# A change to a kernel

A Trainium2 kernel in raw Bass. Each change is traced through the code before it is run; then its result is given, and at the end why.

## The inputs

From the reference program:

~~~python
kernel_name = 'mk_metaformer_d2_conv_nhwc512_r4_b62b75'
~~~

The reference program's inputs, by name, type and shape:

~~~text
x: float32 [2, 16, 64, 128]
L0_conv_pos_bias: float32 [8, 64, 7]
L0_conv_W_qkv: float32 [128, 384]
L0_conv_W_out: float32 [128, 128]
L0_ffn_gate_w: float32 [8, 128]
L0_ffn_gate_b: float32 [8]
L0_ffn_sw1: float32 [2, 512, 128]
L0_ffn_sb1: float32 [2, 512]
L0_ffn_sw2: float32 [2, 128, 512]
L0_ffn_sb2: float32 [2, 128]
L0_ffn_rw1: float32 [8, 512, 128]
L0_ffn_rb1: float32 [8, 512]
L0_ffn_rw2: float32 [8, 128, 512]
L0_ffn_rb2: float32 [8, 128]
L1_conv_mask: float32 [1, 16, 1, 64, 64]
L1_conv_Wq: float32 [128, 128]
L1_conv_bq: float32 [128]
L1_conv_Wk: float32 [128, 128]
L1_conv_bk: float32 [128]
L1_conv_Wv: float32 [128, 128]
L1_conv_bv: float32 [128]
L1_conv_Wp: float32 [128, 128]
L1_conv_bp: float32 [128]
L1_conv_pos_bias: float32 [8, 64, 64]
L1_ffn_gate_w: float32 [8, 128]
L1_ffn_base_w1: float32 [8, 256, 128]
L1_ffn_spline_w1: float32 [8, 256, 128, 8]
L1_ffn_scaler_w1: float32 [8, 256, 128]
L1_ffn_base_w2: float32 [8, 256, 128]
L1_ffn_spline_w2: float32 [8, 256, 128, 8]
L1_ffn_scaler_w2: float32 [8, 256, 128]
L1_ffn_base_w3: float32 [8, 128, 256]
L1_ffn_spline_w3: float32 [8, 128, 256, 8]
L1_ffn_scaler_w3: float32 [8, 128, 256]
~~~

## The kernel

This version passes the check below. Parts that the changes do not touch are left out, as marked.

~~~python
from contextlib import ExitStack
import concourse.bass as bass
import numpy as np
from concourse import mybir
F32 = mybir.dt.float32
U32 = mybir.dt.uint32
I32 = mybir.dt.int32
ACT = mybir.ActivationFunctionType
ALU = mybir.AluOpType
X = mybir.AxisListType.X
P = 128
TOKENS = 2048
TILES = TOKENS // P
GROUP = 4
TURNS = TILES // GROUP
HEADS = 8
DK = 16
PAIRS = HEADS // 2
BLK = 64
NEIGH = 3
FAR = -1.0e30
WINDOWS = 16
EXPERTS = 8
# ... lines 24 to 30 left out
FEAT = BASES + 1
# ... lines 32 to 36 left out
CHOICES = 2
SLOT_TILES = CHOICES * TOKENS // P + EXPERTS - 1
SLOTS = SLOT_TILES * P
KNOTS_PER_UNIT = 2.5
# ... lines 41 to 47 stand in the diff
C_LANE = C_TILE + SLOT_TILES
C_END = C_LANE + 1
class Count:
    def __init__(self, sem, per_turn, credit=0):
        self.sem, self.per_turn, self.credit = sem, per_turn, credit
    def give_credit(self, eng):
# ... lines 54 to 59 stand in the diff
    def after(self, ins):
        ins.then_inc(self.sem, 1)
        self.done += 1
        self.eng.wait_ge(self.sem, self.turn * self.per_turn + self.done if self.per_turn else self.done)
def layer_norm_stats(sb, sem, tag, x_sb, eps):
    stats = sb(f"{tag}_stats", [P, TILES, 6])
    moments = sb(f"{tag}_moments", [P, TILES, 2])
    dev = sb(f"{tag}_dev", [P, TILES])
    rstd = sb(f"{tag}_rstd", [P, TILES])
    s_stats, s_mom, s_dev, s_rstd = (sem(f"{tag}_{n}") for n in ("s_stats", "s_mom", "s_dev", "s_rstd"))
    def vector(eng):
        for t in range(TILES):
            eng.bn_stats(stats[:, t, :], x_sb[:, t, :]).then_inc(s_stats, 1)
        for t in range(TILES):
            eng.wait_ge(s_stats, t + 1)
            eng.bn_aggr(moments[:, t, :], stats[:, t, :]).then_inc(s_mom, 1)
        eng.wait_ge(s_mom, TILES)
        eng.tensor_scalar(dev[:, :], moments[:, :, 1], eps, None, ALU.add).then_inc(s_mom, 1)
        eng.wait_ge(s_dev, 1)
        eng.reciprocal(rstd[:, :], dev[:, :]).then_inc(s_rstd, 1)
        eng.wait_ge(s_rstd, 1)
    def scalar(eng):
# ... lines 82 to 329 stand in the diff
    level = sb(f"{tag}_level", shape)
    rank = sb(f"{tag}_rank", [P, TILES, EXPERTS])
    other = scores.unsqueeze(2).to_broadcast(shape)
    own = scores.unsqueeze(3).to_broadcast(shape)
    first = earlier.rearrange("p (a b) -> p a b", b=EXPERTS).unsqueeze(1).to_broadcast(shape)
    eng.tensor_tensor(above[:, :, :, :], other, own, ALU.is_gt)
    chain.after(eng.tensor_tensor(level[:, :, :, :], other, own, ALU.is_equal))
    chain.after(eng.tensor_tensor(level[:, :, :, :], level[:, :, :, :], first, ALU.mult))
# ... lines 338 to 344 stand in the diff
            return own.enter_context(nc.sbuf_tensor(f"f0_{name}", shape, dt))
        def ps(name, shape):
            return own.enter_context(nc.psum_tensor(f"f0_{name}", shape, F32))
        def sem(name):
            return ctx.enter_context(nc.semaphore(f"f0_{name}"))
        ALL = EXPERTS + SHARED
        moments, rstd, stats_vector, stats_scalar = layer_norm_stats(sb, sem, "ln", x_sb, 1e-5)
        xn = sb("xn", [P, TILES, P])
        nT = sb("nT", [P, TILES, P])
        gate = sb("gate", [P, 2 * EXPERTS])
        b2 = sb("b2", [ALL, P])
        probs = sb("probs", [P, TILES, EXPERTS])
        top = sb("top", [P, TILES])
        mix = sb("mix", [P, TILES, ALL])
# ... lines 359 to 367 left out
        STEPS = 2 * TURNS
        s_small = sem("s_small")
        s_w = [Count(sem(f"s_w{i}"), 16) for i in range(2)]
        normed = sem("normed")
        turned = sem("turned")
        turned_out = sem("turned_out")
# ... lines 374 to 376 left out
        mixed = sem("mixed")
# ... lines 378 to 381 left out
        up = Count(sem("up"), STEPS * CH0)
        acted = Count(sem("acted"), STEPS * CH0, credit=4)
        down = Count(sem("down"), STEPS, credit=TURNS + 1)
        added = Count(sem("added"), STEPS * GROUP, credit=2 * GROUP)
        cols = Count(sem("cols"), 2)
        s_chain = sem("chain")
        with nc.Block() as block:
            @block.sync
# ... lines 390 to 395 stand in the diff
                        eng.dma_start(wt[a][:, :], d["experts0"][bass.ds(2 * i + a, 1), :, :])\
                           .then_inc(s_w[a].sem, 16)
            @block.tensor
            def _(eng):
                acted.give_credit(eng)
                added.give_credit(eng)
                eng.wait_ge(s_small, 32)
                for g in range(TURNS):
                    if g >= 1:
                        eng.wait_ge(turned_out, g)
                    for t in range(GROUP):
                        eng.wait_ge(normed, g * GROUP + t + 1)
                        mm = eng.transpose(ps_t[:, t, :], xn[:, g * GROUP + t, :], ident)
                    mm.then_inc(turned, 1)
                eng.wait_ge(turned_out, TURNS)
                for t in range(TILES):
                    mm = eng.matmul(ps_g[:, t, :], nT[:, t, :], gate[:, 0:EXPERTS], start=True, stop=True)
                mm.then_inc(gated, 1)
                eng.wait_ge(mixed, 1)
                for g in range(TURNS):
# ... lines 416 to 419 left out
                    mm.then_inc(mixT_mm, 1)
# ... lines 421 to 536 left out
    gate = sem("gate")
# ... lines 538 to 542 left out
        shape = [P, PAIRS, 2, BLK]
# ... lines 544 to 574 left out
def route(nc, ctx, x_sb, consts, d, slots_dram, place, lots, shares):
    ident = consts[:, C_ID:C_ID + P]
    with ExitStack() as own:
        def sb(name, shape, dt=F32):
            return own.enter_context(nc.sbuf_tensor(f"rt_{name}", shape, dt))
        def ps(name, shape):
            return own.enter_context(nc.psum_tensor(f"rt_{name}", shape, F32))
        def sem(name):
            return ctx.enter_context(nc.semaphore(f"rt_{name}"))
        moments, rstd, stats_vector, stats_scalar = layer_norm_stats(sb, sem, "ln", x_sb, 1e-5)
        wide = [P, TILES, EXPERTS]
        xn = sb("xn", [P, TILES, P])
        nT = sb("nT", [P, TILES, P])
        gate = sb("gate", [P, EXPERTS])
# ... lines 589 to 594 left out
        total = sb("total", wide)
# ... lines 596 to 598 left out
        before = sb("before", [P, EXPERTS, EXPERTS])
# ... lines 600 to 607 left out
        normed = sem("normed")
        turned = sem("turned")
        turned_out = sem("turned_out")
# ... lines 611 to 613 left out
        s_gap = sem("s_gap")
# ... lines 615 to 617 left out
        s_chain = sem("chain")
        with nc.Block() as block:
# ... lines 620 to 651 left out
            def _(eng):
# ... lines 653 to 693 left out
                for k in range(CHOICES):
                    chain.after(eng.tensor_tensor(picked[:, :, :], choice[k][:, :, :], base[:, :, :], ALU.mult))
                    chain.after(eng.tensor_reduce(total[:, :, k], picked[:, :, :], X, ALU.add))
                    eng.tensor_copy(place[k][:, :], total[:, :, k]).then_inc(placed, 1)
                shape = [P, SLOT_TILES, EXPERTS]
                chain.after(eng.tensor_tensor(begun[:, :, :], start[:, :].unsqueeze(1).to_broadcast(shape),
                                              starts.unsqueeze(2).to_broadcast(shape), ALU.is_le))
                chain.after(eng.tensor_reduce(owner[:, :], begun[:, :, :], X, ALU.add))
                chain.after(eng.tensor_scalar(owner[:, :], owner[:, :], float(P), consts[:, C_LANE:C_LANE + 1],
                                              ALU.mult, ALU.add))
                chain.after(eng.tensor_scalar(lots[:, :], owner[:, :], -float(P), None, ALU.add))
                eng.wait_ge(s_exp, 1)
                chain.after(eng.tensor_scalar(value[0][:, :], value[1][:, :], 1.0, None, ALU.add))
                chain.after(eng.reciprocal(shares[0][:, :], value[0][:, :]))
                chain.after(eng.tensor_tensor(shares[1][:, :], value[1][:, :], shares[0][:, :], ALU.mult))
            @block.gpsimd
            def _(eng):
                eng.wait_ge(placed, CHOICES)
                for k in range(CHOICES):
                    for t in range(TILES):
                        eng.indirect_dma_start(
# ... lines 715 to 728 stand in the diff
    def give_credit(self, eng):
        for s in self.sems:
            eng.sem_inc(s, self.credit)
    def of(self, n):
        return self.sems[n % 2]
    def wait(self, eng, turn, n):
        eng.wait_ge(self.sems[n % 2], turn * 16 + (16 * (n // 2 + 1) + self.credit))
def spline_experts(nc, ctx, ident, slots_dram, y_dram, w12_dram, w3_dram, lots):
    with ExitStack() as own:
        def sb(name, shape, dt=F32):
            return own.enter_context(nc.sbuf_tensor(f"kan_{name}", shape, dt))
        def ps(name, shape):
            return own.enter_context(nc.psum_tensor(f"kan_{name}", shape, F32))
        def sem(name):
            return ctx.enter_context(nc.semaphore(f"kan_{name}"))
        def pair(name, credit=0):
            return ArrivalCount(sem(name + "0"), sem(name + "1"), credit)
# ... lines 746 to 755 left out
            def __init__(self, tag, n, ahead):
                self.t = [sb(f"{tag}t{i}", [P, BASES, n]) for i in range(ahead)] * (3 - ahead)
                self.f = [sb(f"{tag}f{i}", [P, BASES, n]) for i in range(ahead)] * (3 - ahead)
                self.s = [sb(f"{tag}s{i}", [P, n]) for i in range(2)]
                self.near = sb(tag + "near", [P, BASES, n])
                self.far = sb(tag + "far", [P, BASES, n])
                self.turned = TileCount(sem(tag + "turned"))
                self.dist = TileCount(sem(tag + "dist"))
                self.near_square = TileCount(sem(tag + "near_square"))
                self.far_square = TileCount(sem(tag + "far_square"))
                self.near_cube = TileCount(sem(tag + "near_cube"))
                self.far_cube = TileCount(sem(tag + "far_cube"))
                self.near_part = TileCount(sem(tag + "near_part"))
                self.silu = TileCount(sem(tag + "silu"))
                self.ready = TileCount(sem(tag + "ready"))
                self.used = TileCount(sem(tag + "used"))
        px, ph = Part("x", P, 2), Part("h", FF1, 1)
        ps_x = [ps(f"ps_x{i}", [P, P]) for i in range(2)]
# ... lines 774 to 779 left out
        gate = sem("gate")
# ... lines 781 to 798 left out
        with nc.Block() as block:
# ... lines 800 to 846 left out
                def step(turn, n):
                    fetch_x(turn, n + 4)
                    fetch12(turn, n + 2)
                    fetch3(turn, n + 1)
                    store(turn, n - 1)
# ... lines 852 to 856 left out
            def _(eng):
# ... lines 858 to 860 left out
                def turn_x(turn, n):
                    if exists(turn, n):
                        in_x.wait(eng, turn, n)
                        px.silu.wait(eng, turn, n - 2)
                        px.dist.wait(eng, turn, n - 2)
                        eng.transpose(ps_x[n % 2][:, :], slot_x[n % 2][:, :], ident).then_inc(px.turned.sem, 1)
                def layers12(turn, n):
                    if exists(turn, n):
# ... lines 869 to 877 left out
                        mm.then_inc(px.used.sem, 1)
                def turn_h(turn, n):
                    h_ok.wait(eng, turn, n)
                    u_ok.wait(eng, turn, n - 1)
                    ph.silu.wait(eng, turn, n - 1)
                    for k in range(CH1):
                        mm = eng.transpose(ps_ht[:, k, :], h[:, k * P:(k + 1) * P], ident)
                    mm.then_inc(ph.turned.sem, 1)
                def layer3(turn, n):
                    if exists(turn, n):
# ... lines 888 to 891 left out
                        for k in range(CH1):
                            for c in range(FEAT):
                                cols = slice(k * P, (k + 1) * P)
                                lhs = ph.f[n % 2][:, c, cols] if c < BASES else ph.s[n % 2][:, cols]
                                at = (k * FEAT + c) * P
                                mm = eng.matmul(ps_y[:, :], lhs, w3[n % 2][:, at:at + P],
                                                start=(k + c == 0), stop=(k == CH1 - 1 and c == BASES))
                        mm.then_inc(ph.used.sem, 1)
                turn_x(0, 0)
                turn_x(0, 1)
                layers12(0, 0)
# ... lines 903 to 910 stand in the diff
            @block.scalar
            def _(eng):
                px.near_cube.give_credit(eng)
# ... lines 914 to 922 left out
                def distances_x(turn, n):
                    if exists(turn, n):
                        px.turned.wait(eng, turn, n)
# ... lines 926 to 930 left out
                        ins.then_inc(px.dist.sem, 1)
                def silu_x(turn, n):
                    if exists(turn, n):
                        px.turned.wait(eng, turn, n)
                        px.used.wait(eng, turn, n - 2)
                        eng.activation(px.s[n % 2][:, :], ps_x[n % 2][:, :], ACT.Silu).then_inc(px.silu.sem, 1)
# ... lines 937 to 973 left out
                def step(turn, n):
                    half(turn, n)
                    take_h(turn, n)
                    near_part(px, turn, n + 2)
                    distances_x(turn, n + 3)
                    near_square(ph, turn, n)
                    far_square(ph, turn, n)
                    store(turn, n - 1)
                    near_part(ph, turn, n)
                    silu_x(turn, n + 2)
                    near_square(px, turn, n + 3)
                    far_square(px, turn, n + 3)
# ... lines 986 to 1036 left out
                def step(turn, n):
                    product(turn, n)
                    near_cube(px, turn, n + 2)
                    distances_h(turn, n)
                    far_cube(px, turn, n + 2)
                    bases(px, turn, n + 2, 2)
                    near_cube(ph, turn, n)
                    far_cube(ph, turn, n)
                    bases(ph, turn, n, 1)
                tiles(eng, step)
def combine(nc, ctx, x_sb, y_dram, place, shares, out):
    with ExitStack() as own:
        y = [own.enter_context(nc.sbuf_tensor(f"y{k}", [P, TILES, P], F32)) for k in range(CHOICES)]
        fetched = [ctx.enter_context(nc.semaphore(f"fetched{g}")) for g in range(TURNS)]
        added = ctx.enter_context(nc.semaphore("y_added"))
        stored = ctx.enter_context(nc.semaphore("stored"))
        out_v = out.rearrange("(t p) c -> p t c", p=P)
        with nc.Block() as block:
# ... lines 1055 to 1063 left out
            def _(eng):
                for t in range(TILES):
                    if t % GROUP == 0:
                        eng.wait_ge(fetched[t // GROUP], 16 * CHOICES * GROUP)
                    for k in range(CHOICES):
                        if k:
                            eng.wait_ge(added, CHOICES * t + k)
                        eng.scalar_tensor_tensor(x_sb[:, t, :], y[k][:, t, :], shares[k][:, t:t + 1],
                                                 x_sb[:, t, :], ALU.mult, ALU.add).then_inc(added, 1)
            @block.sync
            def _(eng):
                for g in range(TURNS):
                    at = slice(g * GROUP, (g + 1) * GROUP)
                    eng.wait_ge(added, CHOICES * GROUP * (g + 1))
                    eng.dma_start(out_v[:, at, :], x_sb[:, at, :]).then_inc(stored, 16)
                eng.wait_ge(stored, 16 * TURNS)
def build(nc, d, out, stop=9):
    with ExitStack() as ctx:
        def sb(name, shape, dt=F32):
            return ctx.enter_context(nc.sbuf_tensor(name, shape, dt))
        def sem(name):
            return ctx.enter_context(nc.semaphore(name))
# ... lines 1086 to 1097 stand in the diff
            filled = sem("filled")
            def load0(eng):
                eng.dma_start(x_sb[:, :, :], d["x"].rearrange("(t p) c -> p t c", p=P)).then_inc(s_x, 16)
                eng.dma_start(consts[:, :], d["consts"]).then_inc(s_c, 16)
                eng.dma_start(w0_sb[:, :], d["w0"]).then_inc(s_w0, 16)
                eng.dma_start(bias0[:, :, :], d["bias0"]).then_inc(s_w0, 16)
                eng.dma_start(pads0[:, :, :], d["pads0"]).then_inc(s_w0, 16)
            def arrived0(eng):
                eng.wait_ge(s_x, 16)
                eng.wait_ge(s_c, 16)
                eng.wait_ge(s_w0, 48)
            def fill0(eng, logits):
# ... lines 1110 to 1117 stand in the diff
        slots_dram = nc.dram_tensor("slots_dram", (SLOTS, P), F32).ap()
        y_dram = nc.dram_tensor("y_dram", (SLOTS, P), F32).ap()
        window_bias = sb("window_bias", [P, WINDOWS // 2, HEADS, BLK])
        place = [sb(f"place{k}", [P, TILES], U32) for k in range(CHOICES)]
        shares = [sb(f"shares{k}", [P, TILES]) for k in range(CHOICES)]
        lots = sb("lots", [P, SLOT_TILES], U32)
# ... lines 1124 to 1130 stand in the diff
            zero = own.enter_context(nc.sbuf_tensor("zero", [P, SLOT_TILES * P], F32))
            s_w1 = sem("s_w1")
            s_zero = sem("s_zero")
            s_cleared = sem("s_cleared")
            def load1(eng):
# ... lines 1136 to 1140 left out
            def arrived1(eng):
                eng.wait_ge(s_w1, 32)
            def fill1(eng, logits):
                eng.memset(zero[:, :], 0.0).then_inc(s_zero, 1)
# ... lines 1145 to 1152 stand in the diff
def constants():
# ... lines 1154 to 1160 stand in the diff
    c[:, C_EARLIER:C_TILE] = (e[None, :] < e[:, None]).reshape(1, -1)
    c[:, C_TILE:C_LANE] = np.arange(SLOT_TILES) * P
    c[:, C_LANE] = lane
    return c
def layouts(i):
    a = {k: np.asarray(v) for k, v in i.items()}
    f = np.float32
    d = {"x": a["x"].reshape(TOKENS, P), "consts": constants()}
    wqkv = a["L0_conv_W_qkv"]
    d["w0"] = np.concatenate([wqkv, a["L0_conv_W_out"]], 1)
    keys = np.full((HEADS, BLK, BLK + 2 * NEIGH), FAR, f)
    for s in range(BLK):
        keys[:, s, s:s + 2 * NEIGH + 1] = a["L0_conv_pos_bias"][:, s, :]
    rows = keys.reshape(PAIRS, 2 * BLK, -1).transpose(1, 0, 2)
    rows = np.repeat(rows, 2, 1)
# ... lines 1176 to 1214 left out
~~~

## The check

Each version is built for the chip and then run in the instruction-level simulator with its race detector on. The run must end, and the outputs must be finite and agree with the reference within bounds. A version can fail by a data race, a semaphore race, a deadlock, NaN or inf, wrong values, a read of memory that it has not written, or a refusal by the build. The simulator fills memory that was never written with NaN and refuses most reads of bytes that still belong to an earlier tile.

## Change 1, to the kernel above

~~~diff
--- before.py
+++ after.py
@@ -41,7 +41,8 @@
 FIRST_CENTRE = -3.5
 C_ID = 0
 C_HEAD = C_ID + P
-C_UPPER = C_HEAD + HEADS
+C_HALF = C_HEAD + HEADS
+C_UPPER = C_HALF + 2
 C_ONES = C_UPPER + P
 C_EARLIER = C_ONES + P
 C_TILE = C_EARLIER + EXPERTS * EXPERTS
@@ -54,6 +55,14 @@
         eng.sem_inc(self.sem, self.credit)
     def wait(self, eng, turn, n):
         eng.wait_ge(self.sem, turn * self.per_turn + (self.credit + n))
+class TileCount:
+    def __init__(self, sem, times=1, unroll=2, before=2):
+        self.sem, self.times, self.unroll = sem, times, unroll
+        self.credit = before * times
+    def give_credit(self, eng):
+        eng.sem_inc(self.sem, self.credit)
+    def wait(self, eng, turn, n):
+        eng.wait_ge(self.sem, turn * (self.unroll * self.times) + ((n + 1) * self.times + self.credit))
 class Chain:
     def __init__(self, eng, sem, turn=0, per_turn=0, done=0):
         self.eng, self.sem, self.turn, self.per_turn, self.done = eng, sem, turn, per_turn, done
@@ -82,248 +91,297 @@
         eng.wait_ge(s_mom, TILES + 1)
         eng.activation(dev[:, :], dev[:, :], ACT.Sqrt).then_inc(s_dev, 1)
     return moments, rstd, vector, scalar
-def attention(nc, ctx, tag, x_sb, ident, head_cols, load, arrived, keys, bias_of, fill, w, eps):
+def attention(nc, sem, tag, x_sb, consts, load, arrived, keys, bias_of, fill, w, eps):
+    LAG = 4
+    V_BUFFERS = LAG
+    ident = consts[:, C_ID:C_ID + P]
+    head_scales = consts[:, C_HEAD:C_HEAD + HEADS]
+    half_of = [consts[:, C_HALF + i:C_HALF + i + 1] for i in range(2)]
     bq, bk, bv, bp = w.get("bq"), w.get("bk"), w.get("bv"), w.get("bp")
     with ExitStack() as own:
         def sb(name, shape, dt=F32):
             return own.enter_context(nc.sbuf_tensor(f"{tag}_{name}", shape, dt))
+        def two(name, shape):
+            return [sb(f"{name}{i}", shape) for i in range(2)]
         def ps(name, shape):
             return own.enter_context(nc.psum_tensor(f"{tag}_{name}", shape, F32))
-        def sem(name):
-            return ctx.enter_context(nc.semaphore(f"{tag}_{name}"))
         moments, rstd, stats_vector, stats_scalar = layer_norm_stats(sb, sem, "ln", x_sb, eps)
-        xn = sb("xn", [P, GROUP, P])
-        xnT = sb("xnT", [P, GROUP * P])
-        qT = sb("qT", [P, GROUP * P])
-        kT = sb("kT", [P, GROUP * P])
-        v = sb("v", [P, GROUP, P])
-        q_heads = sb("q_heads", [P, 2 * GROUP, HEADS, BLK])
-        logits = [sb(f"logits{i}", [P, HEADS, keys]) for i in range(2)]
-        probs = [sb(f"probs{i}", [P, HEADS, keys]) for i in range(2)]
-        weights = [sb(f"weights{i}", [P, HEADS, BLK]) for i in range(2)]
-        probsT = [sb(f"probsT{i}", [P, PAIRS, P]) for i in range(2)]
-        top = sb("top", [P, 2, HEADS])
-        total = sb("total", [P, 2, HEADS])
-        z = sb("z", [P, GROUP, P])
-        zT = sb("zT", [P, GROUP * P])
-        res = sb("res", [P, GROUP, P])
-        ps_T = ps("ps_T", [P, GROUP, P])
-        ps_qk = ps("ps_qk", [P, GROUP * P])
-        ps_v = ps("ps_v", [P, GROUP, P])
+        xn = two("xn", [P, P])
+        xnT = two("xnT", [P, P])
+        qT = two("qT", [P, P])
+        kT = two("kT", [P, P])
+        v = [sb(f"v{i}", [P, P]) for i in range(V_BUFFERS)]
+        q_heads = two("q_heads", [P, 2, HEADS, BLK])
+        logits = two("logits", [P, HEADS, keys])
+        probs = two("probs", [P, HEADS, keys])
+        weights = two("weights", [P, HEADS, BLK])
+        probsT = two("probsT", [P, PAIRS, P])
+        top = two("top", [P, HEADS])
+        total = two("total", [P, HEADS])
+        zT = two("zT", [P, P])
+        ps_x = ps("ps_x", [P, P])
+        ps_out = ps("ps_out", [P, 1, P])
+        ps_qkv = ps("ps_qkv", [P, 3, P])
         ps_S = [ps(f"ps_S{i}", [P, HEADS, BLK]) for i in range(2)]
         ps_P = ps("ps_P", [P, PAIRS, P])
-        ps_Z = [ps(f"ps_Z{i}", [P, GROUP, P]) for i in range(2)]
-        normed = Count(sem("normed"), GROUP)
-        turned = Count(sem("turned"), 2, credit=2)
-        turned_out = Count(sem("turned_out"), 2, credit=2)
-        proj = Count(sem("proj"), 3, credit=3)
-        q_out = Count(sem("q_out"), 1, credit=1)
-        k_out = Count(sem("k_out"), 1, credit=1)
-        v_out = Count(sem("v_out"), 1)
-        heads = Count(sem("heads"), 1, credit=1)
-        scored = Count(sem("scored"), GROUP)
-        biased = Count(sem("biased"), GROUP, credit=2)
-        shifted = Count(sem("shifted"), GROUP, credit=2)
-        exped = Count(sem("exped"), GROUP)
-        inv = Count(sem("inv"), GROUP)
-        norm_p = Count(sem("norm_p"), GROUP, credit=2)
-        probs_turned = Count(sem("probs_turned"), GROUP, credit=2)
-        probsT_out = Count(sem("probsT_out"), GROUP, credit=1)
-        mixed = Count(sem("mixed"), GROUP, credit=2)
-        z_out = Count(sem("z_out"), 2, credit=2)
-        out_done = Count(sem("out_done"), 1)
-        added = Count(sem("added"), 1, credit=1)
-        s_chain = sem("chain")
+        ps_Z = [ps(f"ps_Z{b}", [P, P]) for b in range(2)]
+        def tile_count(name):
+            return TileCount(sem(name), unroll=LAG, before=LAG)
+        normed = tile_count("normed")
+        turned = tile_count("turned")
+        xnT_ok = tile_count("xnT_ok")
+        proj = tile_count("proj")
+        q_ok = tile_count("q_ok")
+        k_ok = tile_count("k_ok")
+        v_copied = tile_count("v_copied")
+        v_ok = tile_count("v_ok") if bv is not None else v_copied
+        heads_ok = tile_count("heads_ok")
+        scored = tile_count("scored")
+        biased = tile_count("biased")
+        topped = tile_count("topped")
+        shifted = tile_count("shifted")
+        exped = tile_count("exped")
+        summed = tile_count("summed")
+        inv = tile_count("inv")
+        norm_p = tile_count("norm_p")
+        probs_turned = tile_count("probs_turned")
+        probsT_ok = tile_count("probsT_ok")
+        mixed = tile_count("mixed")
+        z_half = tile_count("z_half")
+        z_ok = tile_count("z_ok")
+        out_done = tile_count("out_done")
+        based = tile_count("based")
+        added = tile_count("added")
         gate = sem("gate")
-        CHAIN = 2 * GROUP + (bp is not None)
+        s_gap = sem("gap")
+        assert TILES % LAG == 0
+        def steps(eng, step):
+            for n in range(LAG):
+                step(0, n)
+            with eng.Fori(0, TILES // LAG - 1) as i:
+                for n in range(LAG, 2 * LAG):
+                    step(i, n)
+            for n in range(LAG, 2 * LAG):
+                step(TILES // LAG - 1, n)
+        def stage(work):
+            def run(turn, n):
+                if not isinstance(turn, int) or 0 <= LAG * turn + n < TILES:
+                    work(turn, n)
+            return run
+        def tile(turn, n):
+            return bass.ds(LAG * turn + n, 1)
         with nc.Block() as block:
             @block.sync
             def _(eng):
                 load(eng)
             @block.tensor
             def _(eng):
-                turned_out.give_credit(eng)
-                q_out.give_credit(eng)
-                k_out.give_credit(eng)
-                biased.give_credit(eng)
-                probsT_out.give_credit(eng)
-                z_out.give_credit(eng)
-                added.give_credit(eng)
+                for c in (xnT_ok, q_ok, k_ok, v_copied, biased, probsT_ok, z_ok, added):
+                    c.give_credit(eng)
                 arrived(eng)
-                def score(g, t):
-                    biased.wait(eng, g, t - 1)
+                @stage
+                def turn_x(turn, n):
+                    normed.wait(eng, turn, n)
+                    xnT_ok.wait(eng, turn, n - 1)
+                    eng.transpose(ps_x[:, :], xn[n % 2][:, :], ident).then_inc(turned.sem, 1)
+                @stage
+                def project(turn, n):
+                    xnT_ok.wait(eng, turn, n)
+                    for c in (q_ok, k_ok, v_copied):
+                        c.wait(eng, turn, n - 1)
+                    x, to = xnT[n % 2][:, :], ps_qkv
+                    eng.matmul(to[:, 0, :], w["wq"], x, start=True, stop=True)
+                    eng.matmul(to[:, 1, :], w["wk"], x, start=True, stop=True)
+                    eng.matmul(to[:, 2, :], x, w["wv"], start=True, stop=True).then_inc(proj.sem, 1)
+                @stage
+                def score(turn, n):
+                    heads_ok.wait(eng, turn, n)
+                    k_ok.wait(eng, turn, n)
+                    biased.wait(eng, turn, n - 2)
                     for hp in range(PAIRS):
                         for b in range(2):
-                            at = (2 * t + b) * BLK
-                            mm = eng.matmul(ps_S[t % 2][:, 2 * hp + b, :],
-                                            q_heads[:, 2 * t + b, 2 * hp:2 * hp + 2, :],
-                                            kT[:, at:at + BLK], start=True, stop=True)
+                            mm = eng.matmul(ps_S[n % 2][:, 2 * hp + b, :],
+                                            q_heads[n % 2][:, b, 2 * hp:2 * hp + 2, :],
+                                            kT[n % 2][:, b * BLK:(b + 1) * BLK], start=True, stop=True)
                     mm.then_inc(scored.sem, 1)
-                def turn_probs(g, t):
-                    norm_p.wait(eng, g, t + 1)
-                    probsT_out.wait(eng, g, t)
+                @stage
+                def turn_probs(turn, n):
+                    norm_p.wait(eng, turn, n)
+                    probsT_ok.wait(eng, turn, n - 1)
                     for hp in range(PAIRS):
-                        mm = eng.transpose(ps_P[:, hp, :],
-                                           weights[t % 2][:, 2 * hp:2 * hp + 2, :], ident)
+                        mm = eng.transpose(ps_P[:, hp, :], weights[n % 2][:, 2 * hp:2 * hp + 2, :], ident)
                     mm.then_inc(probs_turned.sem, 1)
-                def mix(g, t):
-                    probsT_out.wait(eng, g, t + 1)
+                @stage
+                def mix(turn, n):
+                    probsT_ok.wait(eng, turn, n)
+                    v_ok.wait(eng, turn, n)
+                    z_ok.wait(eng, turn, n - 1)
                     eng.sem_inc(gate, 1)
-                    for h in range(HEADS):
-                        for b in range(2):
-                            rows = slice(b * BLK, (b + 1) * BLK)
-                            cols = slice((h % 2) * BLK, (h % 2 + 1) * BLK)
-                            mm = eng.matmul(ps_Z[b][rows, t, h * DK:(h + 1) * DK],
-                                            probsT[t % 2][rows, h // 2, cols],
-                                            v[rows, t, h * DK:(h + 1) * DK], start=True, stop=True)
+                    for b in range(2):
+                        rows = slice(b * BLK, (b + 1) * BLK)
+                        for hp in range(PAIRS):
+                            cols = slice(2 * DK * hp, 2 * DK * (hp + 1))
+                            mm = eng.matmul(ps_Z[b][cols, :], v[n % V_BUFFERS][rows, cols],
+                                            probsT[n % 2][rows, hp, :], start=True, stop=True)
                     mm.then_inc(mixed.sem, 1)
-                with eng.Fori(0, TURNS) as g:
-                    turned_out.wait(eng, g, 0)
-                    for t in range(GROUP):
-                        normed.wait(eng, g, t + 1)
-                        mm = eng.transpose(ps_T[:, t, :], xn[:, t, :], ident)
-                    mm.then_inc(turned.sem, 1)
-                    turned_out.wait(eng, g, 1)
-                    k_out.wait(eng, g, 0)
-                    eng.matmul(ps_qk[:, :], w["wq"], xnT[:, :], start=True, stop=True).then_inc(proj.sem, 1)
-                    added.wait(eng, g, 0)
-                    for t in range(GROUP):
-                        mm = eng.matmul(ps_v[:, t, :], xnT[:, t * P:(t + 1) * P], w["wv"], start=True, stop=True)
-                    mm.then_inc(proj.sem, 1)
-                    q_out.wait(eng, g, 1)
-                    eng.matmul(ps_qk[:, :], w["wk"], xnT[:, :], start=True, stop=True).then_inc(proj.sem, 1)
-                    heads.wait(eng, g, 1)
-                    k_out.wait(eng, g, 1)
-                    for s in range(GROUP + 2):
-                        if s < GROUP:
-                            score(g, s)
-                        if 0 <= s - 1 < GROUP:
-                            turn_probs(g, s - 1)
-                        if s - 2 == 0:
-                            v_out.wait(eng, g, 1)
-                            z_out.wait(eng, g, 0)
-                        if 0 <= s - 2 < GROUP:
-                            mix(g, s - 2)
-                    z_out.wait(eng, g, 2)
-                    for t in range(GROUP):
-                        mm = eng.transpose(ps_T[:, t, :], z[:, t, :], ident)
-                    mm.then_inc(turned.sem, 1)
-                    turned_out.wait(eng, g, 2)
-                    for t in range(GROUP):
-                        mm = eng.matmul(ps_v[:, t, :], zT[:, t * P:(t + 1) * P], w["wo"], start=True, stop=True)
-                    mm.then_inc(out_done.sem, 1)
+                @stage
+                def project_out(turn, n):
+                    z_ok.wait(eng, turn, n)
+                    added.wait(eng, turn, n - 1)
+                    eng.matmul(ps_out[:, 0, :], zT[n % 2][:, :], w["wo"], start=True, stop=True)\
+                       .then_inc(out_done.sem, 1)
+                def step(turn, n):
+                    mix(turn, n - 4)
+                    score(turn, n - 2)
+                    project(turn, n - 1)
+                    turn_x(turn, n)
+                    project_out(turn, n - 4)
+                    turn_probs(turn, n - 3)
+                steps(eng, step)
             @block.scalar
             def _(eng):
-                turned.give_credit(eng)
-                norm_p.give_credit(eng)
-                heads.give_credit(eng)
-                probs_turned.give_credit(eng)
-                mixed.give_credit(eng)
+                for c in (turned, proj, heads_ok, scored, mixed, probs_turned, shifted):
+                    c.give_credit(eng)
                 arrived(eng)
                 stats_scalar(eng)
                 eng.preload_act_table(ACT.Exp)
-                def expo(g, t):
-                    shifted.wait(eng, g, t + 1)
-                    eng.activation(probs[t % 2][:, :, :], probs[t % 2][:, :, :], ACT.Exp)\
-                       .then_inc(exped.sem, 1)
-                def copy_probsT(g, t):
-                    probs_turned.wait(eng, g, t + 1)
-                    mixed.wait(eng, g, t - 1)
-                    eng.activation(probsT[t % 2][:, :, :], ps_P[:, :, :], ACT.Copy)\
-                       .then_inc(probsT_out.sem, 1)
-                with eng.Fori(0, TURNS) as g:
-                    turned.wait(eng, g, 1)
-                    proj.wait(eng, g, 0)
-                    eng.activation(xnT[:, :], ps_T[:, :, :], ACT.Copy).then_inc(turned_out.sem, 1)
-                    proj.wait(eng, g, 1)
-                    heads.wait(eng, g, 0)
+                @stage
+                def copy_x(turn, n):
+                    turned.wait(eng, turn, n)
+                    proj.wait(eng, turn, n - 2)
+                    eng.activation(xnT[n % 2][:, :], ps_x[:, :], ACT.Copy).then_inc(xnT_ok.sem, 1)
+                @stage
+                def copy_qkv(turn, n):
+                    proj.wait(eng, turn, n)
+                    heads_ok.wait(eng, turn, n - 2)
                     if bq is not None:
-                        eng.activation(qT[:, :], ps_qk[:, :], ACT.Identity, bias=bq).then_inc(q_out.sem, 1)
+                        eng.activation(qT[n % 2][:, :], ps_qkv[:, 0, :], ACT.Identity, bias=bq)\
+                           .then_inc(q_ok.sem, 1)
                     else:
-                        eng.activation(qT[:, :], ps_qk[:, :], ACT.Copy).then_inc(q_out.sem, 1)
-                    proj.wait(eng, g, 3)
+                        eng.activation(qT[n % 2][:, :], ps_qkv[:, 0, :], ACT.Copy).then_inc(q_ok.sem, 1)
+                    scored.wait(eng, turn, n - 2)
                     if bk is not None:
-                        eng.activation(kT[:, :], ps_qk[:, :], ACT.Identity, bias=bk).then_inc(k_out.sem, 1)
+                        eng.activation(kT[n % 2][:, :], ps_qkv[:, 1, :], ACT.Identity, bias=bk)\
+                           .then_inc(k_ok.sem, 1)
                     else:
-                        eng.activation(kT[:, :], ps_qk[:, :], ACT.Copy).then_inc(k_out.sem, 1)
-                    for s in range(GROUP + 1):
-                        if s < GROUP:
-                            expo(g, s)
-                        if 0 <= s - 1 < GROUP:
-                            copy_probsT(g, s - 1)
-                    mixed.wait(eng, g, GROUP)
-                    for b in range(2):
-                        rows = slice(b * BLK, (b + 1) * BLK)
-                        eng.activation(z[rows, :, :], ps_Z[b][rows, :, :], ACT.Copy).then_inc(z_out.sem, 1)
-                    turned.wait(eng, g, 2)
-                    eng.activation(zT[:, :], ps_T[:, :, :], ACT.Copy).then_inc(turned_out.sem, 1)
+                        eng.activation(kT[n % 2][:, :], ps_qkv[:, 1, :], ACT.Copy).then_inc(k_ok.sem, 1)
+                    mixed.wait(eng, turn, n - V_BUFFERS)
+                    eng.activation(v[n % V_BUFFERS][:, :], ps_qkv[:, 2, :], ACT.Copy).then_inc(v_copied.sem, 1)
+                @stage
+                def exponentials(turn, n):
+                    shifted.wait(eng, turn, n)
+                    eng.activation(probs[n % 2][:, :, :], probs[n % 2][:, :, :], ACT.Exp).then_inc(exped.sem, 1)
+                @stage
+                def copy_probs(turn, n):
+                    probs_turned.wait(eng, turn, n)
+                    mixed.wait(eng, turn, n - 2)
+                    eng.activation(probsT[n % 2][:, :, :], ps_P[:, :, :], ACT.Copy).then_inc(probsT_ok.sem, 1)
+                def step(turn, n):
+                    copy_qkv(turn, n - 1)
+                    copy_x(turn, n)
+                    copy_probs(turn, n - 3)
+                    exponentials(turn, n - 2)
+                steps(eng, step)
             @block.gpsimd
             def _(eng):
-                with eng.Fori(0, TURNS) as g:
-                    for t in range(GROUP):
-                        inv.wait(eng, g, t + 1)
-                        probs_turned.wait(eng, g, t - 1)
-                        eng.tensor_tensor(weights[t % 2][:, :, :], probs[t % 2][:, :, 0:BLK],
-                                          total[:, t % 2, :].unsqueeze(2).to_broadcast([P, HEADS, BLK]),
-                                          ALU.mult).then_inc(norm_p.sem, 1)
+                if bv is not None:
+                    v_ok.give_credit(eng)
+                arrived(eng)
+                @stage
+                def spread_heads(turn, n):
+                    q_ok.wait(eng, turn, n)
+                    scored.wait(eng, turn, n - 2)
+                    shape = [P, 2, HEADS, BLK]
+                    eng.tensor_tensor(q_heads[n % 2][:, :, :, :],
+                                      qT[n % 2][:, :].rearrange("p (b i) -> p b i", b=2).unsqueeze(2).to_broadcast(shape),
+                                      head_scales.unsqueeze(1).unsqueeze(3).to_broadcast(shape), ALU.mult)\
+                       .then_inc(heads_ok.sem, 1)
+                @stage
+                def normalise(turn, n):
+                    inv.wait(eng, turn, n)
+                    probs_turned.wait(eng, turn, n - 2)
+                    eng.tensor_tensor(weights[n % 2][:, :, :], probs[n % 2][:, :, 0:BLK],
+                                      total[n % 2][:, :].unsqueeze(2).to_broadcast([P, HEADS, BLK]), ALU.mult)\
+                       .then_inc(norm_p.sem, 1)
+                @stage
+                def add_bv(turn, n):
+                    v_copied.wait(eng, turn, n)
+                    eng.tensor_tensor(v[n % V_BUFFERS][:, :], v[n % V_BUFFERS][:, :], bv, ALU.add).then_inc(v_ok.sem, 1)
+                @stage
+                def add_bp(turn, n):
+                    normed.wait(eng, turn, n)
+                    eng.sem_inc(gate, 1)
+                    eng.tensor_tensor(x_sb[:, tile(turn, n), :], x_sb[:, tile(turn, n), :], bp.unsqueeze(1), ALU.add)\
+                       .then_inc(based.sem, 1)
+                def step(turn, n):
+                    normalise(turn, n - 3)
+                    spread_heads(turn, n - 1)
+                    if bv is not None:
+                        add_bv(turn, n - 1)
+                    if bp is not None:
+                        add_bp(turn, n)
+                steps(eng, step)
             @block.vector
             def _(eng):
-                proj.give_credit(eng)
-                shifted.give_credit(eng)
+                for c in (normed, topped, summed, exped, inv, norm_p, out_done, z_half, based):
+                    c.give_credit(eng)
                 arrived(eng)
                 stats_vector(eng)
                 fill(eng, logits)
-                with eng.Fori(0, TURNS) as g:
-                    chain = Chain(eng, s_chain, g, CHAIN)
-                    turned.wait(eng, g, 0)
-                    for t in range(GROUP):
-                        at = bass.ds(g * GROUP + t, 1)
-                        eng.tensor_scalar(xn[:, t, :], x_sb[:, at, :],
-                                          moments[:, at, 0], rstd[:, at], ALU.subtract, ALU.mult)\
-                           .then_inc(normed.sem, 1)
-                    q_out.wait(eng, g, 1)
-                    for h in range(HEADS):
-                        ins = eng.tensor_scalar(q_heads[:, :, h, :], qT[:, :].rearrange("p (b i) -> p b i", i=BLK),
-                                                head_cols[:, h:h + 1],
-                                                float(DK) ** -0.5, ALU.mult, ALU.mult)
-                    ins.then_inc(heads.sem, 1)
-                    proj.wait(eng, g, 2)
-                    if bv is not None:
-                        eng.tensor_tensor(v[:, :, :], ps_v[:, :, :],
-                                          bv.unsqueeze(1).to_broadcast([P, GROUP, P]), ALU.add)\
-                           .then_inc(v_out.sem, 1)
-                    else:
-                        eng.tensor_copy(v[:, :, :], ps_v[:, :, :]).then_inc(v_out.sem, 1)
-                    def shift(t):
-                        scored.wait(eng, g, t + 1)
-                        shifted.wait(eng, g, t - 1)
-                        eng.tensor_tensor(logits[t % 2][:, :, 0:BLK], ps_S[t % 2][:, :, :], bias_of(g, t), ALU.add)\
-                           .then_inc(biased.sem, 1)
-                        biased.wait(eng, g, t + 1)
-                        chain.after(eng.tensor_reduce(top[:, t % 2, :], logits[t % 2][:, :, :], X, ALU.max))
-                        norm_p.wait(eng, g, t - 1)
-                        eng.tensor_tensor(probs[t % 2][:, :, :], logits[t % 2][:, :, :],
-                                          top[:, t % 2, :].unsqueeze(2).to_broadcast([P, HEADS, keys]),
-                                          ALU.subtract).then_inc(shifted.sem, 1)
-                    def row_sums(t):
-                        exped.wait(eng, g, t + 1)
-                        chain.after(eng.tensor_reduce(total[:, t % 2, :], probs[t % 2][:, :, :], X, ALU.add))
-                        eng.reciprocal(total[:, t % 2, :], total[:, t % 2, :]).then_inc(inv.sem, 1)
-                    for s in range(GROUP + 1):
-                        if s < GROUP:
-                            shift(s)
-                        if 0 <= s - 1 < GROUP:
-                            row_sums(s - 1)
-                    out_done.wait(eng, g, 1)
-                    at = bass.ds(g * GROUP, GROUP)
-                    src = ps_v[:, :, :]
+                @stage
+                def norm(turn, n):
+                    turned.wait(eng, turn, n - 2)
+                    at = tile(turn, n)
+                    eng.tensor_scalar(xn[n % 2][:, :], x_sb[:, at, :], moments[:, at, 0], rstd[:, at],
+                                      ALU.subtract, ALU.mult).then_inc(normed.sem, 1)
+                @stage
+                def shift(turn, n):
+                    scored.wait(eng, turn, n)
+                    shifted.wait(eng, turn, n - 2)
+                    eng.tensor_tensor(logits[n % 2][:, :, 0:BLK], ps_S[n % 2][:, :, :], bias_of(turn, n), ALU.add)\
+                       .then_inc(biased.sem, 1)
+                    biased.wait(eng, turn, n)
+                    eng.tensor_reduce(top[n % 2][:, :], logits[n % 2][:, :, :], X, ALU.max).then_inc(topped.sem, 1)
+                    topped.wait(eng, turn, n)
+                    norm_p.wait(eng, turn, n - 2)
+                    eng.tensor_tensor(probs[n % 2][:, :, :], logits[n % 2][:, :, :],
+                                      top[n % 2][:, :].unsqueeze(2).to_broadcast([P, HEADS, keys]), ALU.subtract)\
+                       .then_inc(shifted.sem, 1)
+                @stage
+                def row_sums(turn, n):
+                    exped.wait(eng, turn, n)
+                    eng.tensor_reduce(total[n % 2][:, :], probs[n % 2][:, :, :], X, ALU.add).then_inc(summed.sem, 1)
+                    summed.wait(eng, turn, n)
+                    eng.reciprocal(total[n % 2][:, :], total[n % 2][:, :]).then_inc(inv.sem, 1)
+                @stage
+                def join_heads(turn, n):
+                    mixed.wait(eng, turn, n)
+                    out_done.wait(eng, turn, n - 2)
+                    z = [zT[n % 2][:, b * BLK:(b + 1) * BLK] for b in range(2)]
+                    for b in range(2):
+                        ins = eng.tensor_scalar(z[b], ps_Z[b][:, 0:BLK], half_of[0], None, ALU.mult)
+                    ins.then_inc(z_half.sem, 1)
+                    z_half.wait(eng, turn, n)
+                    for b in range(2):
+                        ins = eng.scalar_tensor_tensor(z[b], ps_Z[b][:, BLK:], half_of[1], z[b],
+                                                       ALU.mult, ALU.add)
+                    ins.then_inc(z_ok.sem, 1)
+                @stage
+                def add_out(turn, n):
+                    out_done.wait(eng, turn, n)
                     if bp is not None:
-                        chain.after(eng.tensor_tensor(res[:, :, :], ps_v[:, :, :],
-                                                      bp.unsqueeze(1).to_broadcast([P, GROUP, P]), ALU.add))
-                        src = res[:, :, :]
-                    eng.tensor_tensor(x_sb[:, at, :], x_sb[:, at, :], src, ALU.add).then_inc(added.sem, 1)
-                    assert chain.done == CHAIN
-                added.wait(eng, TURNS, 0)
+                        based.wait(eng, turn, n)
+                    at = tile(turn, n)
+                    eng.tensor_tensor(x_sb[:, at, :], x_sb[:, at, :], ps_out[:, :, :], ALU.add)\
+                       .then_inc(added.sem, 1)
+                def step(turn, n):
+                    row_sums(turn, n - 3)
+                    norm(turn, n)
+                    join_heads(turn, n - 4)
+                    shift(turn, n - 2)
+                    add_out(turn, n - 4)
+                steps(eng, step)
+                added.wait(eng, TILES // LAG - 1, LAG - 1)
 def rank_experts(eng, chain, sb, scores, earlier, tag):
     shape = [P, TILES, EXPERTS, EXPERTS]
     above = sb(f"{tag}_above", shape)
@@ -338,7 +396,7 @@
     chain.after(eng.tensor_tensor(above[:, :, :, :], above[:, :, :, :], level[:, :, :, :], ALU.add))
     chain.after(eng.tensor_reduce(rank[:, :, :], above[:, :, :, :], X, ALU.add))
     return rank
-def gelu_experts(nc, ctx, x_sb, consts, d, pool_work):
+def gelu_experts(nc, ctx, x_sb, consts, d, pool_work, to_clear):
     ident = consts[:, C_ID:C_ID + P]
     with ExitStack() as own:
         def sb(name, shape, dt=F32):
@@ -390,6 +448,8 @@
             def _(eng):
                 eng.dma_start(gate[:, :], d["gate0"]).then_inc(s_small, 16)
                 eng.dma_start(b2[:, :], d["b2"]).then_inc(s_small, 16)
+                for s in to_clear:
+                    eng.sem_clear(s)
                 with eng.Fori(0, HALF) as i:
                     for a in range(2):
                         down.wait(eng, i, (a - 1) * TURNS)
@@ -715,14 +775,6 @@
                             out=slots_dram, out_offset=bass.IndirectOffsetOnAxis(ap=place[k][:, t:t + 1], axis=0),
                             in_=xn[:, t, :], in_offset=None).then_inc(scattered, 16)
                 eng.wait_ge(scattered, 16 * CHOICES * TILES)
-class TileCount:
-    def __init__(self, sem, times=1):
-        self.sem, self.times = sem, times
-        self.credit = 2 * times
-    def give_credit(self, eng):
-        eng.sem_inc(self.sem, self.credit)
-    def wait(self, eng, turn, n):
-        eng.wait_ge(self.sem, turn * (2 * self.times) + ((n + 1) * self.times + self.credit))
 class ArrivalCount:
     def __init__(self, even, odd, credit=0):
         self.sems, self.credit = (even, odd), credit
@@ -903,8 +955,8 @@
                 turn_x(0, 2)
                 def step(turn, n):
                     turn_x(turn, n + 3)
+                    turn_h(turn, n)
                     layer3(turn, n - 1)
-                    turn_h(turn, n)
                     layers12(turn, n + 1)
                 tiles(eng, step)
                 layer3(LOOP, AFTER)
@@ -1086,12 +1138,15 @@
         x_sb = sb("x_sb", [P, TILES, P])
         consts = sb("consts", [P, C_END])
         ident = consts[:, C_ID:C_ID + P]
-        head_cols = consts[:, C_HEAD:C_HEAD + HEADS]
         w0_sb = sb("w0_sb", [P, 4 * P])
         s_x = sem("s_x")
         s_c = sem("s_c")
         s_w0 = sem("s_w0")
-        s_out = sem("s_out")
+        attention_sems = {}
+        def attention_sem(name):
+            if name not in attention_sems:
+                attention_sems[name] = sem(f"att_{name}")
+            return attention_sems[name]
         with ExitStack() as own:
             bias0 = own.enter_context(nc.sbuf_tensor("bias0", [P, HEADS, BLK], F32))
             pads0 = own.enter_context(nc.sbuf_tensor("pads0", [P, HEADS, 2 * NEIGH], F32))
@@ -1110,8 +1165,8 @@
                 for lg in logits:
                     eng.tensor_copy(lg[:, :, BLK:BLK + 2 * NEIGH], pads0[:, :, :]).then_inc(filled, 1)
                 eng.wait_ge(filled, 2)
-            attention(nc, ctx, "a0", x_sb, ident, head_cols, load0, arrived0, BLK + 2 * NEIGH,
-                      lambda g, t: bias0[:, :, :], fill0,
+            attention(nc, attention_sem, "a0", x_sb, consts, load0, arrived0, BLK + 2 * NEIGH,
+                      lambda turn, n: bias0[:, :, :], fill0,
                       {n: w0_sb[:, i * P:(i + 1) * P] for i, n in enumerate(("wq", "wk", "wv", "wo"))}, 1e-6)
         w12_dram = nc.dram_tensor("w12_dram", (EXPERTS * P, W12), F32).ap()
         w3_dram = nc.dram_tensor("w3_dram", (EXPERTS * P, W3), F32).ap()
@@ -1124,7 +1179,7 @@
         with ExitStack() as own:
             work = spline_weights(nc, lambda name, shape: own.enter_context(nc.sbuf_tensor(f"sw_{name}", shape, F32)),
                                   lambda name: sem(f"sw_{name}"), d, w12_dram, w3_dram, window_bias)
-            gelu_experts(nc, ctx, x_sb, consts, d, work)
+            gelu_experts(nc, ctx, x_sb, consts, d, work, attention_sems.values())
         with ExitStack() as own:
             w1_sb = own.enter_context(nc.sbuf_tensor("w1_sb", [P, 4 * P + 2], F32))
             rows1 = own.enter_context(nc.sbuf_tensor("rows1", [P, 2 * P], F32))
@@ -1145,8 +1200,9 @@
             w = {n: w1_sb[:, i * P:(i + 1) * P] for i, n in enumerate(("wq", "wk", "wv", "wo"))}
             w |= {"bq": w1_sb[:, 4 * P:4 * P + 1], "bk": w1_sb[:, 4 * P + 1:4 * P + 2],
                   "bv": rows1[:, 0:P], "bp": rows1[:, P:]}
-            attention(nc, ctx, "a1", x_sb, ident, head_cols, load1, arrived1, BLK,
-                      lambda g, t: window_bias[:, bass.ds((g % 2) * GROUP + t, 1), :, :], fill1, w, 1e-6)
+            attention(nc, attention_sem, "a1", x_sb, consts, load1, arrived1, BLK,
+                      lambda turn, n: window_bias[:, bass.ds((turn * GROUP + n) % (WINDOWS // 2), 1), :, :],
+                      fill1, w, 1e-6)
         route(nc, ctx, x_sb, consts, d, slots_dram, place, lots, shares)
         spline_experts(nc, ctx, ident, slots_dram, y_dram, w12_dram, w3_dram, lots)
         combine(nc, ctx, x_sb, y_dram, place, shares, out)
@@ -1154,7 +1210,8 @@
     c = np.zeros((P, C_END), np.float32)
     lane = np.arange(P)
     c[:, C_ID:C_ID + P] = np.eye(P)
-    c[lane, C_HEAD + lane // DK] = 1.0
+    c[lane, C_HEAD + lane // DK] = DK ** -0.5
+    c[lane, C_HALF + lane // DK % 2] = 1.0
     c[:, C_UPPER:C_UPPER + P] = lane[:, None] < lane[None, :]
     c[:, C_ONES:C_ONES + P] = 1.0
     e = np.arange(EXPERTS)
~~~

### Trace

1. Hunks in order.
- Constants: two `C_HALF` columns are inserted after `C_HEAD`; later offsets move by 2.
- `TileCount` moves up and gains `unroll` and `before`, both defaulting to 2.
- `attention` is rewritten as a per-tile pipeline with `LAG = 4`. It has pairs of SBUF buffers, four `v` buffers, PSUM tensors `ps_x, ps_out, ps_qkv, ps_S0/1, ps_P, ps_Z0/1`, and about 25 tile counts.
- `gelu_experts` gets `to_clear`; sync clears those semaphores.
- Spline: `turn_h(turn, n)` now precedes `layer3(turn, n - 1)`.
- `build`: cached `attention_sem`, new `bias_of` lambdas, `head_cols` and `s_out` removed.
- `constants()`: head columns hold `DK ** -0.5`, and half columns are added.

2. Loop coverage. The prologue runs `step(0, 0..3)`. `Fori(0, 3)` runs n = 4..7 with i = 0, 1, 2, so tiles 4..15. The tail is `step(3, 4..7)`, nominal tiles 16..19. A stage at `n - 4` sees 0..3 at i = 0 and 12..15 in the tail. `norm(3, 4)` is tile 16 and is dropped by `LAG * turn + n < TILES`. `turn_probs(3, 1)` is tile 13 and runs; `(3, 4)` is dropped. Every stage covers 0..15 once. Indices modulo 2 and 4 survive a stride of 4 tiles.

3. Wait values. The value is `4*turn + n + 1 + 4`. Tile 0 needs 5, tile 15 needs 20. The final `added.wait(3, 3)` is 12 + 8 = 20, which equals 4 credit + 16. Smallest value: `mixed.wait` for tile 0 at n = -4 gives 1, met by credit.

4. Can credit and work increments be confused? Each credit must precede the first work increment.
- `turned`: credit from scalar. Vector's `norm(0)` waits for 3, which only the credit can give, and tensor increments after `normed`.
- `shifted`: scalar credit; vector waits for 3 before its first increment.
- `scored` and `heads_ok`: scalar credits; the increments follow `q_ok`, which scalar issues after its credits.
- `probs_turned` and `mixed` follow scalar work as well; `proj` follows `xnT_ok`.
- `q_ok, k_ok, v_copied`: tensor credit; scalar increments after `proj`.
- `biased` follows `scored`; `z_ok` and `added` follow tensor's work.
- `norm_p`, `based`, `exped`, `out_done`: vector gives all its credits before its first `norm`, and the increments follow vector work.
- `v_ok` with `bv`: credit and increments are both on gpsimd.
- `gate` has two incrementing engines, but no printed wait.

This closes.

5. Buffer reuse.
- `xn`: `turned` n-2. `xnT`: `proj` n-2. `qT`: `heads_ok` n-2. `kT` and `q_heads`: `scored` n-2.
- `v[n % 4]`: `mixed` n-4; `add_bv` is followed by `v_ok`, on which `mix` waits.
- `logits` and `top`: `shifted` n-2. `probs`: `norm_p` n-2.
- `weights`: `probs_turned` n-2. `probsT`: `mixed` n-2. `zT`: `out_done` n-2.

What about `total`? `row_sums(n)` has no `norm_p` wait, and gpsimd reads `total[n % 2]` in `normalise(n-2)`. `shift(n)` stands earlier in vector order and executed `norm_p.wait(eng, turn, n - 2)`. Closed.

6. PSUM. Eight tensors, each at most 2 KiB: 1+1+1+2+1+2 = 8 banks. If small tensors packed together, `ps_x` and `ps_out` would share a bank. The passing spline block alternates two `[P, P]` tensors `ps_x0/1` between engines, which fits one bank each. The allocator itself is not printed.
- `ps_qkv` is rewritten after `q_ok, k_ok, v_copied` n-1; its three complete `start` matmuls never accumulate across each other, so cleared bits do no harm.
- `ps_x` is guarded by `xnT_ok` n-1, `ps_S` by `biased` n-2, `ps_P` by `probsT_ok` n-1, `ps_Z` by `z_ok` n-1, `ps_out` by `added` n-1.

In `mix`, the row tiles at 0 and 64 write `ps_Z[0]` and `ps_Z[1]`. The Trainium skill's PSUM page forbids different row tiles in one bank at once; here each has its own bank. Output partitions 32·hp start on legal column tiles.

7. Values. `ps_S` has partitions (parity, i), columns (2hp+b, j). The transpose gives `ps_P[(b,j), hp, (parity,i)]`. `mix` gives `ps_Z[b][c, parity*64+i]` for the 32 channels of pair hp. Channel c needs parity `(c // 16) % 2`, and `C_HALF + lane // DK % 2` parses to that. `z[b]` takes half 0 from columns 0:64 and half 1 from 64:. `zT` is [channel, token], the right stationary operand for `wo`. The scale 0.25 is now in `head_scales`, once. The bias index `(4*turn + n) % 8` equals the tile modulo 8, as before.

8. Same-engine dependency in `join_heads`: `z_half` rides only on b = 1. Does it cover b = 0? The Trainium skill's TensorE page gives VectorE a strict FIFO queue, and `z_half.wait` stands before the reads. Each instruction has one PSUM tensor input. In `shift` and `row_sums`, waits on `biased`, `topped` and `summed` separate writer and reader.

9. Gpsimd operands. `spread_heads` reads SBUF only, with three free dims, as `rank_experts` uses. `add_bv` reads `v` from SBUF. `add_bp` writes x tile n after `normed` n; stats of all tiles finished earlier. `add_out` waits `based`. No PSUM operand.

10. Deadlock, step n.
- Vector `row_sums(n-3)` needs `exped` from step n-1; `norm(n)` needs `turned` n-2.
- Tensor `mix(n-4)`, `score(n-2)` and `project(n-1)` need products of step n-1 or earlier. `turn_x(n)` needs `normed` n, and `project_out` needs `join_heads`, which needs only `mixed`.
- `turn_probs(n-3)` needs `norm_p`, from `inv`, first in vector's step.
- Scalar's `copy_probs` follows, and `exponentials(n-2)` needs `shift`, which needs `scored` already issued.
- `add_out(n-4)` needs `out_done`. No cycle.

11. Clearing. The a0 counts hold 20 at its end. Sync clears them in the gelu block, with a0's block before it and a1's after. Every final tile increment has a waiter: `turned` and `proj` by scalar, `heads_ok` by tensor, `z_half` and `added` by vector. `gate` increments are issued before the block ends. `v_ok` is created only in a1, hence after the dict is walked, and is fresh. The order relies on `Block` joining engines, on which buffer reuse between blocks also rests.

12. Spline swap. `turn_h(n)` waits `h_ok` n, `u_ok` n-1 and `ph.silu` n-1. Does any of these need `layer3(n-1)`? `layers12(n)` was issued in step n-1, and the printed `product(n)` and `half(n)` lead their steps. `bases(ph, n)` may need `ph.used` n-1, but stands after `product(n)`. The store of n-1 stands after `take_h(n)` and needs `layer3`, which waits behind nothing it blocks. `ps_ht` reuse keeps its own waits. The bodies of `half`, `product` and `take_h` are left out.

13. Space: `q_heads` falls from 16 KiB to 8 KiB, other group buffers shrink, and semaphores decrease through sharing.

14. Weighing. No fault stands. The riskiest new access is `row_sums` overwriting `total[n % 2]`, closed by `norm_p.wait(eng, turn, n - 2)` in `shift`. The semaphore clears come next, closed by the block boundaries. The forecast is a pass, with remaining doubt on the clears and the omitted spline lines.

Verdict before the run: it passes the check (chance of passing: 82 in 100).

### Result

The version passed the check.

## Why change 1 passed

A near version failed with a data race:

~~~text
PsumBankConflict: PSUM bank conflict (core 0): DVE READ(a1_ps_qkv) and the earlier Activation READ(a1_ps_qkv) both use PSUM bank 2, partitions 0-31, and nothing orders them: the earlier instruction is Activation instruction #270 and engine DVE is only synchronized with Activation instructions through #269.
Prior Instruction I-2414 : ACT Activation wait:S[att_heads_ok]>=3 out=[dt.float32@a1_qT0_set:[[128, 128], [1, 128]]] in=[dt.float32@a1_ps_qkv_set:[[384, 128], [1, 128]], dt.float32@w1_sb_set+512:[[514, 128], [1, 1]], 1, 0] func=ActivationFunctionType.Identity  update:S[att_q_ok]++1
[cut]
~~~

From that version to this one (the hunks that bear on the fault; 5 others are left out):

~~~diff
--- before.py
+++ after.py
@@ -265,7 +266,6 @@
                     else:
                         eng.activation(kT[n % 2][:, :], ps_qkv[:, 1, :], ACT.Copy).then_inc(k_ok.sem, 1)
-                    if bv is None:
-                        mixed.wait(eng, turn, n - V_BUFFERS)
-                        eng.activation(v[n % V_BUFFERS][:, :], ps_qkv[:, 2, :], ACT.Copy).then_inc(v_ok.sem, 1)
+                    mixed.wait(eng, turn, n - V_BUFFERS)
+                    eng.activation(v[n % V_BUFFERS][:, :], ps_qkv[:, 2, :], ACT.Copy).then_inc(v_copied.sem, 1)
                 @stage
                 def exponentials(turn, n):
@@ -303,4 +305,8 @@
                        .then_inc(norm_p.sem, 1)
                 @stage
+                def add_bv(turn, n):
+                    v_copied.wait(eng, turn, n)
+                    eng.tensor_tensor(v[n % V_BUFFERS][:, :], v[n % V_BUFFERS][:, :], bv, ALU.add).then_inc(v_ok.sem, 1)
+                @stage
                 def add_bp(turn, n):
                     normed.wait(eng, turn, n)
@@ -327,9 +335,4 @@
                     eng.tensor_scalar(xn[n % 2][:, :], x_sb[:, at, :], moments[:, at, 0], rstd[:, at],
                                       ALU.subtract, ALU.mult).then_inc(normed.sem, 1)
-                @stage
-                def copy_v(turn, n):
-                    proj.wait(eng, turn, n)
-                    mixed.wait(eng, turn, n - V_BUFFERS)
-                    eng.tensor_tensor(v[n % V_BUFFERS][:, :], ps_qkv[:, 2, :], bv, ALU.add).then_inc(v_ok.sem, 1)
                 @stage
                 def shift(turn, n):
@@ -377,6 +380,4 @@
                     join_heads(turn, n - 4)
                     shift(turn, n - 2)
-                    if bv is not None:
-                        copy_v(turn, n - 1)
                     add_out(turn, n - 4)
                 steps(eng, step)
~~~

The most fragile place is bank sharing in `ps_qkv`: q, k and v parts sit in one `[P, 3, P]` fp32 tensor of 1.5 KiB, which one bank holds. `proj` releases all three parts at once. In this version all three reads are `eng.activation` calls in `copy_qkv` on the scalar queue, ending in `v[n % V_BUFFERS][:, :], ps_qkv[:, 2, :], ACT.Copy`. The bias is added afterwards by `add_bv`, SBUF to SBUF, on gpsimd. `project` waits for `q_ok`, `k_ok` and `v_copied` of the previous tile before rewriting the bank.

In the near version, `copy_v` on the vector engine read `ps_qkv[:, 2, :]` after only `proj` and `mixed`. Nothing ordered it after the scalar reads of q and k. The message names this: a DVE read and Activation #270 (`a1_qT0`, wait `att_heads_ok>=3`, which is tile 0) on bank 2, partitions 0-31, with DVE synchronized only through #269. That the DVE read is `copy_v` is likely; its instruction line is cut, but only that vector stage read `ps_qkv`.

The rule is in the message and in the skill's PSUM page: two engines may not access one bank and quadrant at once, reads against reads and disjoint columns included. The kernel before the change kept `ps_v` separate from `ps_qk`.

The trace in hindsight. The forecast was right. Step 6 came nearest to deciding it, but of `ps_qkv` it asked when the bank is rewritten, never which engines read `ps_qkv` together; the real risk was not closed explicitly. Step 11 is false: "The a0 counts hold 20 at its end". `based` holds 4 there, because `bp` is None in a0 and only vector's credit reaches it; the clear still resets it. Step 10 is false where it says that `join_heads` "needs only `mixed`": it also waits for `out_done` of two tiles earlier, which tensor issued two steps before, so no cycle follows. Step 14's riskiest access, `total`, is safely closed but is not the risk that the near run exposed. Steps 11 and 12 rested on `Block` joining engines and on omitted spline bodies, and step 6 on the allocator; the pass settles these for the simulator. Step 8 takes FIFO queueing as cover for b = 0's completion; the simulator accepted it, the chip is not run.

To carry over. When several matmul results are packed into one PSUM bank, list every engine that reads any part of it and check that reads by different engines are ordered, even on disjoint columns; guarding only the next rewrite is not enough.
